# A change to a kernel

A Trainium2 kernel in Tile. Each change is traced through the code before it is run; then its result is given, and at the end why.

## The inputs

From the reference program:

~~~python
kernel_name = 'mk_seq_preln_d2_jaxref_r8_1abd85'
~~~

The reference program's inputs, by name, type and shape:

~~~text
L0_attn_z: float32 [2, 1024, 128]
L0_attn_wq: float32 [128, 64]
L0_attn_wk: float32 [128, 64]
L0_attn_wv: float32 [128, 64]
L0_attn_fcq_w: float32 [64, 1024]
L0_attn_fcq_b: float32 [1024]
L0_attn_fck_w: float32 [64, 1024]
L0_attn_fck_b: float32 [1024]
L0_attn_fcv_w: float32 [64, 1024]
L0_attn_fcv_b: float32 [1024]
L0_attn_fco_w: float32 [1024, 128]
L0_attn_fco_b: float32 [128]
L0_ffn_router_w: float32 [8, 128]
L0_ffn_up_proj: float32 [8, 128, 256]
L0_ffn_down_proj: float32 [8, 128, 128]
L1_attn_W_kv_down: float32 [128, 128]
L1_attn_W_k_up: float32 [128, 128]
L1_attn_W_v_up: float32 [128, 128]
L1_attn_W_q: float32 [128, 128]
L1_attn_W_q_rope: float32 [128, 32]
L1_attn_W_k_rope: float32 [128, 32]
L1_attn_W_o: float32 [128, 128]
L1_ffn_Wr1: float32 [128, 32]
L1_ffn_br1: float32 [32]
L1_ffn_Wr2: float32 [32, 8]
L1_ffn_br2: float32 [8]
L1_ffn_Ws1: float32 [128, 512]
L1_ffn_bs1: float32 [512]
L1_ffn_Ws2: float32 [512, 128]
L1_ffn_bs2: float32 [128]
L1_ffn_We1: float32 [8, 128, 512]
L1_ffn_be1: float32 [8, 512]
L1_ffn_We2: float32 [8, 512, 128]
L1_ffn_be2: float32 [8, 128]
~~~

## The kernel

This version passes the check below. Parts that the changes do not touch are left out, as marked.

~~~python
import math
from contextlib import ExitStack
from itertools import chain
import concourse.bass as bass
import concourse.tile as tile
from concourse import mybir
from concourse.bass_types import dram_disjoint_views
from concourse._compat import with_exitstack
from concourse.masks import make_identity
F32 = mybir.dt.float32
I32 = mybir.dt.int32
U32 = mybir.dt.uint32
AF = mybir.ActivationFunctionType
ALU = mybir.AluOpType
AX = mybir.AxisListType
ET = mybir.EngineType
P = 128
C = 128
NB = 2
T = 1024
NT = T // P
QB = 512
NQB = T // QB
TPB = QB // P
EPS = 1e-5
NEG = -1e30
H0, D0 = 16, 64
H1, D1, DR = 16, 8, 32
NE = 8
NI = 4
def sorted_tiles(nt):
    return (2 * nt * 128 - NE) // 128 + NE
NS = sorted_tiles(NT)
AHEAD = 7
UP_AHEAD = 3
def bc(ap, shape):
    return ap.to_broadcast(list(shape))
@with_exitstack
def two_layers(ctx, tc, a, out):
    nc = tc.nc
    const = ctx.enter_context(tc.tile_pool(name="const", bufs=1))
    psum = {}
    def enter_psum(stack, ns, nt, na):
        for k, bufs in (("s", ns), ("t", nt), ("a", na)):
            psum[k] = stack.enter_context(tc.tile_pool(name=f"ps{k}", bufs=bufs, space=bass.MemoryType.PSUM))
    small = ctx.enter_context(tc.tile_pool(name="small", bufs=4))
    def wide():
        return psum["s"].tile([P, 2 * QB], F32, tag="s", name="ps_s")
    def bank():
        return psum["t"].tile([P, QB], F32, tag="t", name="ps_t")
    def acc_bank():
        return psum["a"].tile([P, QB], F32, tag="a", name="ps_a")
    def load(pool, name, shape, src, eng):
        t = pool.tile(list(shape), F32, tag=name, name=name)
        eng.dma_start(out=t if len(src.shape) == 2 else t.rearrange("p (a b) -> p a b", b=src.shape[-1])
                      if len(shape) == 2 else t, in_=src)
        return t
    xs = []
    for b in range(NB):
        xb = const.tile([P, NT, C], F32, tag=f"x{b}", name=f"x{b}")
# ... lines 61 to 64 left out
    ident = const.tile([P, P], F32, tag="ident", name="ident")
    make_identity(nc, ident)
    ones_row = const.tile([1, P], F32, tag="ones_row", name="ones_row")
    nc.vector.memset(ones_row, 1.0)
    eps_col = const.tile([P, 1], F32, tag="eps_col", name="eps_col")
    nc.vector.memset(eps_col, EPS)
    neg_half = const.tile([P, 1], F32, tag="neg_half", name="neg_half")
    nc.vector.memset(neg_half, -0.5)
    late0 = ctx.enter_context(ExitStack())
    f0w = late0.enter_context(tc.tile_pool(name="f0w", bufs=1, side="right"))
    enter_psum(ctx, 2, 3, 1)
    def root(r, v, gap=1):
        n = r.shape[1]
        w, z = [small.tile([P, NT], F32, tag=f"rt{k}", name=f"rt{k}", bufs=1)[:, :n] for k in range(2)]
        nc.vector.tensor_scalar(w, v, EPS, None, ALU.add)
        nc.gpsimd.tensor_tensor(r, w, bc(neg_half, [P, n]), ALU.pow)
        for _ in range(gap):
            yield
        nc.vector.tensor_tensor(z, r, r, ALU.mult)
        nc.vector.tensor_tensor(z, z, w, ALU.mult)
        nc.vector.tensor_scalar(z, z, -0.5, 1.5, ALU.mult, ALU.add)
        nc.vector.tensor_tensor(r, r, z, ALU.mult)
    def shift(mv, rstd):
        nm = small.tile([P, NT], F32, tag="shift", name="shift", bufs=2)[:, :rstd.shape[1]]
        nc.vector.scalar_tensor_tensor(nm, mv[:, :, 0], -1.0, rstd, ALU.mult, ALU.mult)
        return nm
    def layernorm_steps(b, pool, got, bufs=2, tag="lnT", first=False, gap=1):
        xb = xs[b]
        stats = small.tile([P, NT, 6], F32, tag="bnst", name="bnst", bufs=2)
        mv = small.tile([P, NT, 2], F32, tag="bnmv", name="bnmv", bufs=2)
# ... lines 95 to 99 left out
        rstd = small.tile([P, NT], F32, tag="rstd", name="rstd", bufs=2)
# ... lines 101 to 107 left out
        lnT = pool.tile([C, T], F32, tag=tag, name=tag, bufs=bufs)
        got.append(lnT)
        ys = []
        for n in range(NT // 2 + 1):
# ... lines 112 to 116 left out
            if n < NT // 2:
                for t in (2 * n, 2 * n + 1):
                    y = small.tile([P, C], F32, tag="lny", name="lny", bufs=4)
# ... lines 120 to 126 left out
    def picks(lg, nt, softmax_of_top, hots, gates):
        shape = [P, nt, NE]
        rank = rank3[:, :nt, :]
        def t3(tag):
            return small.tile([P, NT, NE], F32, tag=tag, name=tag, bufs=1)[:, :nt, :]
        def t2(tag):
            return small.tile([P, NT, 1], F32, tag=tag, name=tag, bufs=1)[:, :nt, :]
# ... lines 134 to 142 left out
        def pick(values, tag, hot):
            m, r = t2(f"r_m{tag}"), t2(f"r_k{tag}")
            eq = t3("r_eq")
            nc.vector.tensor_reduce(m[:, :, 0], values, AX.X, ALU.max)
            nc.vector.tensor_tensor(eq, values, bc(m, shape), ALU.is_equal)
            nc.vector.tensor_tensor(eq, eq, rank, ALU.mult)
            nc.vector.tensor_reduce(r[:, :, 0], eq, AX.X, ALU.max)
            nc.vector.tensor_tensor(hot, eq, bc(r, shape), ALU.is_equal)
            return m
        m1 = pick(pr, "1", hots[0])
        yield
        rest = t3("r_rest")
        nc.vector.scalar_tensor_tensor(rest, hots[0], -2.0, pr, ALU.mult, ALU.add)
        m2 = pick(rest, "2", hots[1])
        yield
        den = t2("r_den")
# ... lines 159 to 170 left out
    def gates0(b, got):
# ... lines 172 to 174 left out
        lg = small.tile([P, NT, NE], F32, tag="r_lg", name="r_lg", bufs=1)
        nc.vector.tensor_copy(lg, ps[:, :NT * NE].rearrange("p (t e) -> p t e", e=NE))
        yield
        hot1, hot2 = [small.tile([P, NT, NE], F32, tag=f"r_h{k}", name=f"r_h{k}", bufs=1) for k in (1, 2)]
        g1, g2 = [small.tile([P, NT, 1], F32, tag=f"r_g{k}", name=f"r_g{k}", bufs=1) for k in (1, 2)]
        yield from picks(lg, NT, False, [hot1, hot2], [g1, g2])
        shape = [P, NT, NE]
        gate = small.tile(shape, F32, tag="gate0", name="gate0", bufs=NB)
# ... lines 183 to 186 left out
    def route0(b, pool, tag, bufs, got, gap):
        yield from layernorm_steps(b, pool, got, bufs, tag, gap=gap)
        yield
        yield from gates0(b, got)
# ... lines 191 to 219 left out
    def places(hots, got):
# ... lines 221 to 223 left out
        hot = small.tile([P, NT, NE], F32, tag="s_hot", name="s_hot", bufs=1)[:, :nt, :]
        nc.vector.tensor_tensor(hot, hots[:, 0], hots[:, 1], ALU.add)
        below = f1.tile([P, QB], F32, tag="r1", name="below")[:, :P]
# ... lines 227 to 233 left out
        both = small.tile([P, 2, NT, NE], F32, tag="s_pos", name="s_pos", bufs=1)[:, :, :nt, :]
        nc.vector.tensor_copy(both, ps[:, :2 * n].rearrange("p (k t e) -> p k t e", k=2, e=NE))
        pos, upto_tile = both[:, 0], both[:, 1]
        for t in range(1, nt):
            nc.vector.tensor_tensor(upto_tile[:, t, :], upto_tile[:, t, :], upto_tile[:, t - 1, :], ALU.add)
# ... lines 239 to 242 left out
        wide_e = small.tile(square, F32, tag="s_sq", name="s_sq", bufs=1)
        tiles = small.tile([P, NE], F32, tag="s_tl", name="s_tl", bufs=1)
        upto = small.tile([P, 1, NE], F32, tag="s_up", name="s_up", bufs=1)
# ... lines 246 to 249 left out
        base = small.tile([P, 1, NE], F32, tag="s_bs", name="s_bs", bufs=1)
# ... lines 251 to 253 left out
        rows = small.tile([P, 2 * NT], F32, tag="s_rw", name="s_rw", bufs=1)[:, :2 * nt].rearrange("p (k t) -> p k t", k=2)
# ... lines 255 to 257 left out
        ge = small.tile([1, NS, NE], F32, tag="s_ge", name="s_ge", bufs=1)[:, :ns, :]
        ef = small.tile([1, NS], F32, tag="s_ef", name="s_ef", bufs=1)[:, :ns]
        ei = small.tile([1, NS], I32, tag="s_ei", name="s_ei", bufs=2)[:, :ns]
# ... lines 261 to 264 left out
    def tokens_of(rows, gates, got):
# ... lines 266 to 269 left out
        ge = f1.tile([P, QB], F32, tag="r1", name="ge")[:, :n * (ns + 1)].rearrange("p (n s) -> p n s", n=n)
        nc.vector.tensor_tensor(ge, bc(rows.unsqueeze(2), [P, n, ns + 1]),
                                bc(steps128[:, :, :ns + 1], [P, n, ns + 1]), ALU.is_ge)
        low = small.tile([P, 2 * NT], F32, tag="s_lo", name="s_lo", bufs=1)[:, :n]
# ... lines 274 to 276 left out
        tile_hot = a1.tile([P, 2 * QB], F32, tag="hs", name="hot")[:, :2 * n * ns].rearrange("p (n o s) -> p n o s", n=n, o=2)
# ... lines 278 to 284 left out
        place_hot = f1.tile([P, 2 * NT, P], F32, tag="place_hot", name="place_hot")
# ... lines 286 to 290 left out
        at = bank()
# ... lines 292 to 294 left out
        atT = f1.tile([P, QB], F32, tag="r1", name="atT")[:2 * ns, :P]
        nc.scalar.copy(atT, at[:2 * ns, :P])
        yield
        at = bank()
        nc.tensor.transpose(at[:, :2 * ns], atT, ident[:2 * ns, :2 * ns])
        gate = small.tile([P, NS], F32, tag="s_gt", name="s_gt", bufs=NB)[:, :ns]
        nc.scalar.copy(gate, at[:, ns:2 * ns])
        row = at[:, :ns]
        idx = small.tile([P, NS], F32, tag="s_ix", name="s_ix", bufs=2)[:, :ns]
        nc.vector.scalar_tensor_tensor(idx, row, 0.0, nobody[:, :ns], ALU.is_equal, ALU.mult)
        to = small.tile([P, NS], U32, tag="s_to", name="s_to", bufs=NB)[:, :ns]
        nc.vector.scalar_tensor_tensor(to, row, -1.0, idx, ALU.add, ALU.add)
        idx = small.tile([P, NS], F32, tag="s_ix", name="s_ix", bufs=2)[:, :ns]
        nc.vector.tensor_scalar(idx, row, float(T), -float(T), ALU.is_gt, ALU.mult)
        nc.vector.scalar_tensor_tensor(idx, row, -1.0, idx, ALU.add, ALU.add)
        token = small.tile([P, NS], U32, tag="s_id", name="s_id", bufs=NB)[:, :ns]
        nc.vector.tensor_scalar(token, idx, 0.0, None, ALU.max)
        got += [token, to, gate]
    zero = const.tile([P, 1], F32, tag="zero", name="zero")
    nc.gpsimd.memset(zero, 0.0)
    routed0 = {0: [], 1: []}
    with ExitStack() as st:
        w0 = st.enter_context(tc.tile_pool(name="w0", bufs=1))
        a0 = st.enter_context(tc.tile_pool(name="a0", bufs=1))
        dr = st.enter_context(tc.tile_pool(name="dr0", bufs=2, space=bass.MemoryType.DRAM))
        NP = H0 // 2
        wqk = load(w0, "wqk", [C, 2 * D0], a["wqk"], nc.scalar)
        wv = load(w0, "wv", [C, D0], a["wv"], nc.scalar)
        fcqk = w0.tile([P, H0 * D0], F32, tag="fcqk", name="fcqk")
# ... lines 324 to 330 left out
        scaled_bq = w0.tile([P, NP], F32, tag="scaled_bq", name="scaled_bq")
# ... lines 332 to 334 left out
        steps128 = const.tile([P, 1, NS + 1], F32, tag="steps128", name="steps128")
        before = const.tile([P, NE, NE], F32, tag="before", name="before")
        nth = const.tile([1, NS], F32, tag="nth", name="nth")
# ... lines 338 to 345 left out
        def latents(b):
# ... lines 347 to 349 left out
            zqk = a0.tile([P, T], F32, tag="zqk", name="zqk", bufs=2)
            zv = a0.tile([P, NT, D0], F32, tag="zv", name="zv", bufs=2)
# ... lines 352 to 363 left out
        def output_weights():
            fcvT = w0.tile([P, NP, D0], F32, tag="fcvT", name="fcvT")
# ... lines 366 to 379 left out
        def output_bias():
            ps = bank()
            for j in range(NP):
                nc.tensor.matmul(ps[:1, :C], bias["v"][:, j:j + 1], fco[:, j, :],
                                 start=(j == 0), stop=(j == NP - 1))
            row = w0.tile([1, C], F32, tag="obrow", name="obrow")
            nc.vector.tensor_tensor(row, ps[:1, :C], fco_b, ALU.add)
            ps = bank()
            nc.tensor.matmul(ps[:, :C], ones_row, row, start=True, stop=True)
            full = w0.tile([P, C], F32, tag="obias", name="obias")
            nc.vector.tensor_copy(full, ps[:, :C])
            return full
        pairs = {}
        def project_qk(b, pr, n):
            if n == 0:
                qk = a0.tile([P, 2, T], F32, tag="qk", name="qk", bufs=2)
                pairs[b, pr] = qk
            qk = pairs[b, pr]
            z, cols = lat[b][0], slice(n * QB, (n + 1) * QB)
            got = [acc_bank(), bank()]
            for h in range(2):
                rows = slice(h * D0, (h + 1) * D0)
                nc.tensor.matmul(got[h], fcqk[rows, pr * P:(pr + 1) * P], z[rows, cols], start=True, stop=True)
            for h, (scale, add) in enumerate(((1.0 / math.sqrt(D0), scaled_bq), (1.0, bias["k"]))):
                nc.scalar.activation(qk[:, h, cols], got[h], AF.Identity, bias=add[:, pr:pr + 1], scale=scale)
        units = [(b, pr, qt) for b in range(NB) for pr in range(NP) for qt in range(NT)]
        N = len(units)
        probs, probsT, sums, recips, accs, aoTs = {}, {}, {}, {}, {}, {}
        def scores(i):
            b, pr, qt = units[i]
            qk = pairs[b, pr]
            s = [wide(), wide()]
            for n in range(2):
                for h in range(2):
                    rows = slice(h * D0, (h + 1) * D0)
                    nc.tensor.matmul(s[h][:, n * QB:(n + 1) * QB], qk[rows, 0, qt * P:(qt + 1) * P],
                                     qk[rows, 1, n * QB:(n + 1) * QB], start=True, stop=True)
            return s
        def maximum(s):
            nmx = small.tile([P, 1], F32, tag="nmx", name="nmx", bufs=4)
            p = a0.tile([P, T], F32, tag="p", name="p", bufs=4)
            nc.vector.tensor_tensor_reduce(p, s, bc(zero, [P, T]), -1.0, 3e38, ALU.add, ALU.min, nmx)
            return p, nmx
        def exponentials(i, moved):
            b, pr, qt = units[i]
            if qt == 0:
                sums[b, pr] = small.tile([P, 2, NT], F32, tag="ssum0", name="ssum0", bufs=3)
            ssum = sums[b, pr]
            probs[i] = []
            for h, (p, nmx) in enumerate(moved):
                nc.scalar.activation(p, p, AF.Exp, bias=nmx, scale=-1.0, accum_out=ssum[:, h, qt:qt + 1])
                probs[i].append(p)
        def reciprocals(key):
            rs = small.tile([P, 2, NT], F32, tag="rs0", name="rs0", bufs=2)
            nc.vector.reciprocal(rs, sums.pop(key))
            return rs
        def scale(key, rs):
# ... lines 437 to 439 left out
            rows = small.tile([2 * NT, P], F32, tag="rsT0", name="rsT0", bufs=2)
            nc.scalar.copy(rows, ps[:2 * NT, :P])
            r = a0.tile([P, T], F32, tag="recip", name="recip", bufs=2)
            flat = dr.tile([2, T], F32, tag="flat", name="flat")
# ... lines 444 to 448 left out
        def fill(i, h):
            ps = [bank(), bank()]
            for k in range(NT):
                for r in range(2):
                    rows = slice(r * 64, (r + 1) * 64)
                    nc.tensor.transpose(ps[r][:, k * 64:(k + 1) * 64], probs[i][h][rows, k * P:(k + 1) * P],
                                        ident[rows, rows])
            return ps
        def evict(i, h, ps, copy):
            for r in range(2):
                copy(probsT[i][h][:, :, r * 64:(r + 1) * 64], ps[r].rearrange("p (j q) -> p j q", q=64))
        def values(i):
# ... lines 461 to 471 left out
            if qt % TPB == TPB - 1:
                if (pr, qt) == (0, TPB - 1):
                    aoTs[b] = a0.tile([P, NP, T], F32, tag="aoT", name="aoT", bufs=2)
                nb = qt // TPB
                nc.vector.tensor_copy(aoTs[b][:, pr, nb * QB:(nb + 1) * QB], acc)
        def project_out(b, t0, nt, js):
            ps = bank()
            for q in range(nt):
                t = t0 + q
                for j in js:
                    nc.tensor.matmul(ps[:, q * C:(q + 1) * C], aoTs[b][:, j, t * P:(t + 1) * P], wout[:, j, :],
                                     start=(j == js[0]), stop=(j == js[-1]))
            xv = xs[b][:, t0:t0 + nt, :].rearrange("p t c -> p (t c)")
            nc.vector.tensor_tensor(xv, ps[:, :nt * C], xv, ALU.add)
        with tc.manual_schedule(engines={ET.PE, ET.DVE, ET.Activation}):
# ... lines 487 to 491 left out
            wout = w0.tile([P, NP, C], F32, tag="wout", name="wout")
            extra = [latents(1), output_weights()]
            routing = route0(0, f0w, "lnT", 1, routed0[0], 1)
            temp = [lambda: a0.tile([P, T], F32, tag="pT", name="h0", bufs=6)[:, :QB],
                    lambda: a0.tile([P, T], F32, tag="p", name="o0", bufs=4)[:, :QB]]
            experts = experts0(0, routed0[0], temp)
            for i in range(N + 3):
                s = scores(i) if i < N else None
                if 1 <= i <= N:
                    probsT[i - 1] = [a0.tile([P, NT, P], F32, tag="pT", name="pT", bufs=6) for _ in range(2)]
# ... lines 502 to 512 left out
                if i >= N:
                    if i == N + 1:
                        scale(done, rs)
                        for t0 in (0, TPB):
                            project_out(NB - 1, t0, TPB, range(NP - 1))
                    experts(i < N + 2)
                    continue
                b, pr, qt = units[i]
# ... lines 521 to 538 left out
    w1 = ctx.enter_context(tc.tile_pool(name="w1", bufs=1))
    wkv = load(w1, "wkv", [C, C], a["w_kv_down"], nc.sync)
    wqk1 = {}
    for k in "qk":
        w = w1.tile([C, 3, 2, 64], F32, tag=f"w{k}1", name=f"w{k}1")
# ... lines 544 to 551 left out
    wo1 = w1.tile([H1 * D1, 2, C], F32, tag="wo1", name="wo1")
# ... lines 553 to 555 left out
    cosT = w1.tile([P, T], F32, tag="cosT", name="cosT")
    sinT = w1.tile([P, T], F32, tag="sinT", name="sinT")
    hmask = w1.tile([P, 4], F32, tag="hmask", name="hmask")
# ... lines 559 to 566 left out
    cmask = w1.tile([P, T], F32, tag="cmask", name="cmask")
    nc.gpsimd.memset(cmask[:, :T - P], 0.0)
    nc.sync.dma_start(out=cmask[:, T - P:], in_=a["c_causal"])
    a1 = ctx.enter_context(tc.tile_pool(name="a1", bufs=1))
    vx = a1.tile([P, NT, 4, 104], F32, tag="vx", name="vx")
    nc.gpsimd.memset(vx, 0.0)
    qTs, kTs, ckvs, qms = {}, {}, {}, {}
    def prepare(b):
        got = []
        yield from layernorm_steps(b, a1, got, 1, gap=1 if b else 5)
        lnT = got[0]
        def latents():
            ckvs[b] = a1.tile([C, T], F32, tag="ckv", name="ckv")
            for n in range(NQB):
                yield
                cols = slice(n * QB, (n + 1) * QB)
                ps = bank()
                nc.tensor.matmul(ps, wkv, lnT[:, cols], start=True, stop=True)
                nc.scalar.copy(ckvs[b][:, cols], ps)
        def rotated(k, src, scale, keep, bufs):
            w = wqk1[k].rearrange("c m o d -> c m (o d)")
            keep[b] = o = [a1.tile([P, T], F32, tag=f"{k}{g}", name=f"{k}{g}", bufs=bufs) for g in range(2)]
            for n in range(NQB):
                cols = slice(n * QB, (n + 1) * QB)
                rot = a1.tile([P, QB], F32, tag="rot", name="rot", bufs=2)
# ... lines 592 to 598 left out
        def queries():
            yield from rotated("q", lnT, 1.0 / math.sqrt(D1 + DR), qTs, 1)
# ... lines 601 to 606 left out
    def mask_queries(b, qt):
        qm = a1.tile([P, 8, P], F32, tag="qm", name="qm", bufs=2)
        for g in range(2):
            nc.gpsimd.tensor_tensor(qm[:, g * 4:(g + 1) * 4, :],
                                    bc(qTs[b][g][:, qt * P:(qt + 1) * P].unsqueeze(1), [P, 4, P]),
                                    bc(hmask.unsqueeze(2), [P, 4, P]), ALU.mult)
        qms[b, qt] = qm
    def spread_values(b):
        for n in range(NQB):
            ps = bank()
            for q in range(TPB):
                t = n * TPB + q
                nc.tensor.matmul(ps[:, q * P:(q + 1) * P], ckvs[b][:, t * P:(t + 1) * P], wv1,
                                 start=True, stop=True)
            for h in range(4):
                nc.vector.tensor_copy(vx[:, n * TPB:(n + 1) * TPB, :, h * 32:h * 32 + D1],
                                      ps.rearrange("p (t g h d) -> p t g h d", t=TPB, g=4, d=D1)[:, :, :, h, :])
    with tc.manual_schedule(engines={ET.PE, ET.DVE, ET.Activation, ET.Pool}):
        temp[:] = [lambda: a1.tile([P, 2 * T], F32, tag="pT", name="h0", bufs=2)[:, :QB],
                   lambda: a1.tile([P, 2 * T], F32, tag="p", name="o0", bufs=2)[:, :QB]]
        routing = route0(1, a1, "k0", 2, routed0[1], 5)
        while experts():
            for _ in range(2):
                next(routing, None)
# ... lines 631 to 633 left out
        left = 0
        experts = experts0(1, routed0[1], temp)
        experts()
        while experts():
            for _ in range(2):
                left += next(steps, 1) is None
# ... lines 640 to 644 left out
    w2 = ctx.enter_context(tc.tile_pool(name="w2", bufs=1, side="right"))
# ... lines 646 to 650 left out
    bs1h = w2.tile([P, NI], F32, tag="bs1h", name="bs1h")
# ... lines 652 to 657 left out
    f1 = ctx.enter_context(tc.tile_pool(name="f1", bufs=1, side="right"))
    dr1 = ctx.enter_context(tc.tile_pool(name="dr1", bufs=1, space=bass.MemoryType.DRAM))
    normed, results, views = [], [], []
    for b in range(NB):
        normed.append(dr1.tile([T, C], F32, tag="normed", name="normed", bufs=NB))
        results.append(nc.dram_tensor(f"results{b}", (2 * T + NS * P, C), F32).ap())
        views.append(dram_disjoint_views(results[b], NS))
    upper = load(w2, "upper", [P, P], a["c_causal"], nc.gpsimd)
    ones = w2.tile([P, P], F32, tag="ones", name="ones")
    nc.gpsimd.memset(ones, 1.0)
    number = w2.tile([P, 2, NT], F32, tag="number", name="number")
    nc.gpsimd.iota(number, [[T, 2], [P, NT]], base=1, channel_multiplier=1, allow_small_or_imprecise_dtypes=True)
    place = w2.tile([P, P], F32, tag="place", name="place")
    nc.gpsimd.iota(place, [[1, P]], base=0, channel_multiplier=0, allow_small_or_imprecise_dtypes=True)
    nobody = w2.tile([P, NS], F32, tag="nobody", name="nobody")
    nc.gpsimd.iota(nobody, [[P, NS]], base=2 * T + 1, channel_multiplier=1, allow_small_or_imprecise_dtypes=True)
    ys, norms, hots, gains, rows_of, tiles_of = {}, {}, {}, {}, {}, {}
    def route1(b, t0, nt, tag_y, tag_n):
        if t0 == 0:
            y = a1.tile([P, T], F32, tag=tag_y, name="y1", bufs=1 if tag_y == "ckv" else 2)
            ys[b] = y.rearrange("p (t c) -> p t c", c=C)
            norms[b] = a1.tile([C, T], F32, tag=tag_n, name="lnT1", bufs=1 if tag_n == "lnT" else 2)
            gains[b] = small.tile([P, 2, NT], F32, tag="s_g", name="s_g", bufs=NB)
            hots[b] = small.tile([P, 2, NT, NE], F32, tag="s_h", name="s_h", bufs=NB)
        y, lnT = ys[b], norms[b]
        tiles = slice(t0, t0 + nt)
        cols = slice(t0 * P, (t0 + nt) * P)
        n = nt * P
        mv = small.tile([P, NT, 2], F32, tag="bnmv", name="bnmv", bufs=2)
        stats = small.tile([P, NT, 6], F32, tag="bnst", name="bnst", bufs=2)
        for t in range(t0, t0 + nt):
            nc.vector.bn_stats(stats[:, t, :], xs[b][:, t, :])
            nc.vector.bn_aggr(mv[:, t, :], stats[:, t, :])
        yield
        rstd = small.tile([P, NT], F32, tag="rstd", name="rstd", bufs=2)[:, tiles]
        yield from root(rstd, mv[:, tiles, 1], 2 if nt == 1 else 1)
        nm = shift(mv[:, tiles], rstd)
        for q in range(nt):
            nc.scalar.activation(y[:, t0 + q, :], xs[b][:, t0 + q, :], AF.Identity, bias=nm[:, q:q + 1],
                                 scale=rstd[:, q:q + 1])
        yield
        ps = bank()
        for q in range(nt):
            t = t0 + q
            nc.tensor.transpose(ps[:, q * P:(q + 1) * P], y[:, t, :], ident)
        nc.scalar.copy(lnT[:, cols], ps[:, :n])
        if nt > 1:
            nc.sync.dma_start(out=normed[b][t0 * P:(t0 + nt) * P, :].rearrange("(t p) c -> p t c", p=P),
                              in_=y[:, tiles, :])
        nc.gpsimd.tensor_tensor(xs[b][:, tiles, :], xs[b][:, tiles, :], bc(bs2.unsqueeze(1), [P, nt, C]), ALU.add)
        yield
        r1 = f1.tile([P, QB], F32, tag="r1", name="r1")
        nc.vector.memset(r1[32:33, :n], 1.0)
        ps = bank()
        nc.tensor.matmul(ps[:32, :n], wr1, lnT[:, cols], start=True, stop=True)
        nc.vector.tensor_scalar(r1[:32, :n], ps[:32, :n], br1, 0.0, ALU.add, ALU.max)
        yield
        ps = bank()
        for q in range(nt):
            nc.tensor.matmul(ps[:, q * NE:(q + 1) * NE], r1[:33, q * P:(q + 1) * P], wr2, start=True, stop=True)
        logits = small.tile([P, NT, NE], F32, tag="r_lg", name="r_lg", bufs=1)[:, :nt, :]
        nc.vector.tensor_copy(logits, ps[:, :nt * NE].rearrange("p (t e) -> p t e", e=NE))
        yield from picks(logits, nt, True, [hots[b][:, k, tiles, :] for k in range(2)],
                         [gains[b][:, k, tiles].unsqueeze(2) for k in range(2)])
        yield
    def send1(b, nt):
        got = []
        yield from places(hots[b][:, :, :nt], got)
        rows, tiles_of[b] = got
        yield
        got = []
        yield from tokens_of(rows, gains[b][:, :, :nt], got)
        rows_of[b] = got
        yield
    def biased1(ps, bias):
        h = f1.tile([P, NI * P], F32, tag="h1", name="h1", bufs=3)
        nc.vector.tensor_tensor(h.rearrange("p (f t) -> p f t", f=NI), ps.rearrange("p (f t) -> p f t", f=NI),
                                bc(bias.unsqueeze(2), [P, NI, P]), ALU.add)
        th = f1.tile([P, NI * P], F32, tag="th1", name="th1", bufs=1)
        nc.scalar.activation(th, h, AF.Tanh, scale=0.5)
        return h, th
    def hidden1(h, th):
        nc.vector.scalar_tensor_tensor(h, th, 1.0, h, ALU.add, ALU.mult)
        return h
    def expert_weights(e):
        w = f1.tile([C, NI * P], F32, tag="we1", name="we1", bufs=UP_AHEAD + 1)
        nc.sync.dma_start(out=w, in_=a["we1"][bass.ds(e, 1)].rearrange("e c d -> (e c) d"))
        return w
    def experts1(b, nt, early):
# ... lines 747 to 749 left out
        def fetch(s):
            if s < ns:
                got[s] = f1.tile([P, C], F32, tag="back", name="back", bufs=AHEAD + 1)
                nc.gpsimd.indirect_dma_start(
                    out=got[s], out_offset=None, in_=normed[b][:nt * P, :],
                    in_offset=bass.IndirectOffsetOnAxis(ap=token[:, s:s + 1], axis=0))
        def numbers(s0):
            n = min(TPB, ns - s0)
            _, v = nc.values_load_multi_w_load_instructions(
                tiles_of[b][:, s0:s0 + n], engines={ET.SP, ET.PE, ET.DVE}, min_val=0, max_val=NE - 1,
                skip_runtime_bounds_check_because="a count that is limited to NE - 1")
            for s in range(s0, s0 + n):
                vals[s] = v[s - s0]
        def first(s):
            if s < ns:
                if s % TPB == 0:
                    numbers(s)
                up[s] = expert_weights(vals[s])
# ... lines 768 to 773 left out
        for i in range(-1, ns + 3):
# ... lines 775 to 800 left out
            if 2 <= i <= ns + 1:
                o[j] = f1.tile([P, C], F32, tag="o1", name="o1", bufs=6)
                nc.vector.scalar_tensor_tensor(o[j], ps[:, :C], 0.5, be2[:, bass.ds(vals[j] * C, C)],
                                               ALU.mult, ALU.add)
            for q in range(0 if i < 0 else i + 2, min(i + 3, ns)):
                xT[q] = f1.tile([C, P], F32, tag="xT1", name="xT1", bufs=3)
                nc.scalar.copy(xT[q], ps[:, (2 + q % 2) * C:(3 + q % 2) * C])
    def all_experts1(b, t):
        gate = small.tile([P, 2, NE], F32, tag="gate1", name="gate1", bufs=1)
# ... lines 810 to 814 left out
        for i in range(NE + 3):
# ... lines 816 to 828 left out
            if 2 <= i <= NE + 1:
# ... lines 830 to 834 left out
                o[e] = f1.tile([P, C], F32, tag="o1", name="o1", bufs=6)
                nc.vector.scalar_tensor_tensor(o[e], ps[:, :C], 0.5, be2[:, e * C:(e + 1) * C], ALU.mult, ALU.add)
            yield
    def store(b, t0, nt):
        rows = slice(t0 * P, (t0 + nt) * P)
        nc.sync.dma_start(out=out[b, rows, :].rearrange("(t p) c -> p t c", p=P), in_=xs[b][:, t0:t0 + nt, :])
    def combine1(b, nt, wait):
        for _ in range(wait):
            yield
        z = a1.tile([P, 2, NT, C], F32, tag="pT", name="z", bufs=2)
        groups = [(t0, min(TPB, nt - t0)) for t0 in range(0, nt, TPB)]
        for t0, n in groups:
            for k in range(2):
                rows = k * T + t0 * P
                nc.sync.dma_start(out=z[:, k, t0:t0 + n], in_=results[b][rows:rows + n * P, :].rearrange("(t p) c -> p t c", p=P))
        for _ in range(4):
            yield
        for t0, n in groups:
            yield
            xv = xs[b][:, t0:t0 + n, :]
            for k in range(2):
                nc.vector.tensor_tensor(xv, z[:, k, t0:t0 + n], xv, ALU.add)
            store(b, t0, n)
    def shared1(b, n):
        cols = slice(n * QB, (n + 1) * QB)
        xv = xs[b][:, n * TPB:(n + 1) * TPB, :].rearrange("p t c -> p (t c)")
        begun = None
        def end():
            h, th = begun
            nc.vector.scalar_tensor_tensor(h, th, 1.0, h, ALU.add, ALU.mult)
        for i2 in range(NI // 2):
            hs = a1.tile([P, 2 * QB], F32, tag="hs", name="hs").rearrange("p (i n) -> p i n", i=2)
            for i in (0, 1):
                if i:
                    end()
                f = 2 * i2 + i
                x, h = bank(), hs[:, i, :]
                nc.tensor.matmul(x, ws1[:, f * P:(f + 1) * P], norms[b][:, cols], start=True, stop=True)
                nc.scalar.activation(h, x, AF.Identity, bias=bs1[:, f:f + 1])
                th = a1.tile([P, QB], F32, tag="rot", name="ths", bufs=2)
                nc.scalar.activation(th, x, AF.Tanh, bias=bs1h[:, f:f + 1], scale=0.5)
                begun = h, th
                yield
            end()
            yield
            ps = bank()
            for q in range(TPB):
                for i in (0, 1):
                    nc.tensor.matmul(ps[:, q * C:(q + 1) * C], hs[:, i, q * P:(q + 1) * P], ws2[:, 2 * i2 + i, :],
                                     start=(i == 0), stop=(i == 1))
            nc.vector.scalar_tensor_tensor(xv, ps, 0.5, xv, ALU.mult, ALU.add)
            yield
    with ExitStack():
        units = [(b, qt, pr) for b in range(NB) for qt in range(NT) for pr in range(8)]
        N = len(units)
        probs, probsT, sums, recips, accs, outs = {}, {}, {}, {}, {}, {}
        def short(i):
            return i < N and units[i][1] < TPB
        def scores(i):
            b, qt, pr = units[i]
            nk = (qt + 1) * P
            if short(i):
                both = wide()
                s = [both[:, h * QB:(h + 1) * QB] for h in range(2)]
            else:
                s = [wide(), wide()]
            for n in range((nk + QB - 1) // QB):
                w = min(QB, nk - n * QB)
                for h in range(2):
                    rows = slice(h * 64, h * 64 + 64)
                    nc.tensor.matmul(s[h][:, n * QB:n * QB + w], qms[b, qt][rows, pr, :],
                                     kTs[b][pr // 4][rows, n * QB:n * QB + w], start=True, stop=True)
            return s
        def maximum(i, s, to):
            nk = (units[i][1] + 1) * P
            nmx = small.tile([P, 1], F32, tag="nmx", name="nmx", bufs=4)
            nc.vector.tensor_tensor_reduce(to[:, :nk], s[:, :nk], cmask[:, T - nk:], -1.0, 3e38,
                                           ALU.add, ALU.min, nmx)
            return nmx
        def maxima(i, s):
            if short(i):
                return s, [maximum(i, s[h], s[h]) for h in range(2)]
            p = a1.tile([P, 2, T], F32, tag="p", name="p", bufs=2)
            return [p[:, h, :] for h in range(2)], [maximum(i, s[h], p[:, h, :]) for h in range(2)], p
        def exponentials(i, s, nmx, p=None):
            b, qt, pr = units[i]
            nk = (qt + 1) * P
            if pr == 0:
                sums[b, qt] = small.tile([P, H1], F32, tag="ssum1", name="ssum1", bufs=2)
            if p is None:
                p = a1.tile([P, 2, T], F32, tag="p", name="p", bufs=2)
            probs[i] = p
            for h in range(2):
                head = pr // 4 * 8 + h * 4 + pr % 4
                nc.scalar.activation(p[:, h, :nk], s[h][:, :nk], AF.Exp, bias=nmx[h], scale=-1.0,
                                     accum_out=sums[b, qt][:, head:head + 1])
        def blocks(i):
            return [(h, j) for h in range(2) for j in range(units[i][1] + 1)]
        def fill(i, f):
            ps = [bank(), bank()]
            for c, (h, j) in enumerate(blocks(i)[8 * f:8 * f + 8]):
                for r in range(2):
                    rows = slice(r * 64, (r + 1) * 64)
                    nc.tensor.transpose(ps[r][:, c * 64:(c + 1) * 64], probs[i][rows, h, j * P:(j + 1) * P],
                                        ident[rows, rows])
            return ps
        def evict(i, f, r, ps, copy):
            n = min(8, len(blocks(i)) - 8 * f)
            copy(probsT[i][:, 8 * f:8 * f + n, r * 64:(r + 1) * 64],
                 ps[r][:, :n * 64].rearrange("p (j q) -> p j q", q=64))
        def reciprocals(key):
            full = small.tile([P, H1 + H1 // 2, D1], F32, tag="rsw1", name="rsw1", bufs=1)
            total = sums.pop(key)
            nc.vector.reciprocal(full[:, :H1, :], bc(total.unsqueeze(2), [P, H1, D1]))
            nc.vector.reciprocal(full[:, H1:, :], bc(total[:, :H1 // 2].unsqueeze(2), [P, H1 // 2, D1]))
            return full.rearrange("p h d -> p (h d)")
        def spread(key, full):
            ps = bank()
            for k in range(2):
                nc.tensor.matmul(ps[:, k * P:(k + 1) * P], full[:, k * 64:k * 64 + P], ident, start=True, stop=True)
            r = small.tile([P, 2 * P], F32, tag="recip1", name="recip1", bufs=1)
            nc.scalar.copy(r, ps[:, :2 * P])
            recips[key] = r
        def values(i):
            b, qt, pr = units[i]
            if pr == 0:
                accs[b, qt] = acc_bank()
            acc = accs[b, qt]
            for j in range(qt + 1):
                for h in range(2):
                    g = pr // 4 * 2 + h
                    k = j % 2
                    to = (g + 2 * k) % 4
                    nc.tensor.matmul(acc[to * 32:(to + 1) * 32, k * P:(k + 1) * P],
                                     vx[:, j, g, pr % 4 * 24:pr % 4 * 24 + 32], probsT[i][:, h * (qt + 1) + j, :],
                                     start=(pr % 4 == 0 and j < 2), stop=(pr % 4 == 3 and j + 2 > qt))
            del probsT[i]
            if pr == 7:
                n = min(2, qt + 1) * P
                aoT = small.tile([H1 * D1, 2 * P], F32, tag="ao1", name="ao1", bufs=1)
                nc.vector.tensor_tensor(aoT[:, :n], acc[:, :n], recips.pop((b, qt))[:, :n], ALU.mult)
                outs[b, qt] = aoT
        def project_out(b, qt):
            ps = bank()
            aoT = outs.pop((b, qt))
            for k in range(min(2, qt + 1)):
                nc.tensor.matmul(ps[:, :C], aoT[:, k * P:(k + 1) * P], wo1[:, k, :], start=(k == 0),
                                 stop=(k == min(1, qt)))
            xv = xs[b][:, qt, :]
            nc.vector.tensor_tensor(xv, ps[:, :C], xv, ALU.add)
        with tc.manual_schedule(engines={ET.PE, ET.DVE, ET.Activation, ET.Pool}):
            steps = prepare(1)
            experts = experts1(0, NT, AHEAD)
            last = N // 2 + 8 * (NT - 1) + 3
            side = [(N // 2 + 3, route1(0, 0, TPB, "ckv", "lnT")), (0, route1(0, TPB, TPB, "ckv", "lnT")),
                    (0, send1(0, NT)), (0, shared1(0, 0)), (0, shared1(0, 1)),
                    (N // 2 + 8 * TPB + 3, route1(1, 0, TPB, "k0", "k1")),
                    (last, route1(1, TPB, 3, "k0", "k1")), (0, send1(1, NT - 1))]
            def work(i):
                while side and i >= side[0][0] and next(side[0][1], N) is not None:
                    side.pop(0)
            issued, ended = {}, None
            def issue(i):
                s = scores(i)
                issued[i] = maxima(i, s)
            for i in range(N + 3):
                ends = units[i - 1][:2] if 1 <= i <= N and units[i - 1][2] == 7 else None
                ahead = short(i) and short(i + 1)
                if i < N and i not in issued:
                    if ahead:
                        issue(i)
                    else:
                        s = scores(i)
                if ahead:
                    issue(i + 1)
                if ended:
                    spread(*ended)
                ended = None
                if 1 <= i <= N:
                    probsT[i - 1] = a1.tile([P, 2 * NT, P], F32, tag="pT", name="pT", bufs=2)
                    ps = fill(i - 1, 0)
                    if not short(i - 1):
                        for r in range(2):
                            evict(i - 1, 0, r, ps, nc.scalar.copy)
                if i < N:
                    if i in issued:
                        exponentials(i, *issued.pop(i))
                    else:
                        exponentials(i, *maxima(i, s))
                if 1 <= i <= N and short(i - 1):
                    evict(i - 1, 0, 0, ps, nc.vector.tensor_copy)
                    evict(i - 1, 0, 1, ps, nc.scalar.copy)
                if ends:
                    ended = ends, reciprocals(ends)
                if i >= last:
                    work(i)
                if 2 <= i <= N + 1:
                    values(i - 2)
                    if units[i - 2] == (0, NT - 1, 7):
                        spread_values(1)
                if 1 <= i <= N and not short(i - 1):
                    ps = fill(i - 1, 1)
                    for r in range(2):
                        evict(i - 1, 1, r, ps, nc.vector.tensor_copy)
                probs.pop(i - 1, None)
                if i >= 3 and units[i - 3][2] == 7:
                    project_out(*units[i - 3][:2])
                work(i)
                if i >= N // 2 + 8 * TPB and i % 2:
                    next(experts, None)
                if i < N:
                    b, qt, pr = units[i]
                    if b == 0 and qt >= 2 and (i % 2 or qt >= NT - 2) and (left > 6 or (qt, pr) >= (NT - 2, 3)):
                        next(steps, None)
                        left -= 1
                    if (b, qt, pr) == (0, NT - 1, 4):
                        for _ in steps:
                            pass
                    if qt + 1 < NT and pr == 0:
                        mask_queries(b, qt + 1)
                    elif b + 1 < NB and (qt, pr) == (NT - 1, 5):
                        mask_queries(b + 1, 0)
            def run(*steps):
                return any([next(g, N) is None for g in steps])
            half, rest = shared1(1, 0), chain(route1(1, NT - 1, 1, "k0", "k1"), shared1(1, 1))
            while side:
                work(N)
                run(experts) or run(half)
                run(rest)
            after = experts1(1, NT - 1, 1)
            for _ in range(AHEAD):
                run(after)
                run(experts) or run(half) or run(rest)
            while run(experts):
                run(after)
            combining = combine1(0, NT, 6)
            while run(after):
                run(half) or run(rest)
                run(combining)
            while run(half) or run(rest):
                pass
            dense, combining = all_experts1(1, NT - 1), combine1(1, NT - 1, 0)
            while run(combining, dense):
                pass
            store(1, NT - 1, 1)
def _arrays(i):
    import numpy as np
    def row(v):
        return np.asarray(v).reshape(1, -1)
    def rotary(w):
        w = np.asarray(w)
        return [w, w[:, DR // 2:], w[:, :DR // 2]]
    def heads_and_rotary(w, r):
        w = np.asarray(w)
        return np.stack([np.concatenate([w[:, g * 64:(g + 1) * 64], *rotary(r)], 1) for g in range(2)])
    a0 = {k: np.asarray(i[f"L0_attn_{k}"]) for k in
          ("z", "wq", "wk", "wv", "fcq_w", "fcq_b", "fck_w", "fck_b", "fcv_w", "fcv_b", "fco_w", "fco_b")}
    f1 = {k: np.asarray(i[f"L1_ffn_{k}"]) for k in
          ("Wr1", "br1", "Wr2", "br2", "Ws1", "bs1", "Ws2", "bs2", "We1", "be1", "We2", "be2")}
    a = {
        "x": a0["z"], "wqk": np.concatenate([a0["wq"], a0["wk"]], 1), "wv": a0["wv"],
        "fco_w": a0["fco_w"], "fco_b": row(a0["fco_b"]),
        "router_w": np.asarray(i["L0_ffn_router_w"]).T,
        "up_proj": i["L0_ffn_up_proj"], "down_proj": i["L0_ffn_down_proj"],
        "w_kv_down": i["L1_attn_W_kv_down"], "w_v_up": i["L1_attn_W_v_up"], "w_o": i["L1_attn_W_o"],
        "wk1": heads_and_rotary(i["L1_attn_W_k_up"], i["L1_attn_W_k_rope"]),
        "wq1": heads_and_rotary(i["L1_attn_W_q"], i["L1_attn_W_q_rope"]),
        "wr1": f1["Wr1"], "br1": f1["br1"].reshape(-1, 1),
        "wr2": np.concatenate([f1["Wr2"], row(f1["br2"])], 0),
        "ws1": f1["Ws1"], "bs1": f1["bs1"].reshape(NI, P).T, "ws2": f1["Ws2"], "bs2": f1["bs2"].reshape(-1, 1),
        "we1": f1["We1"], "be1": f1["be1"].reshape(NE, NI, P).transpose(2, 0, 1),
        "we2": f1["We2"], "be2": f1["be2"],
    }
    for k in "qkv":
        a[f"fc{k}"] = np.concatenate([a0[f"fc{k}_w"], row(a0[f"fc{k}_b"])], 0)
    f = np.float32
    inv_freq = (f(1.0) / f(10000.0) ** (np.arange(0, DR, 2, dtype=f) / f(DR))).astype(f)
    angle = np.outer(np.arange(T, dtype=f), inv_freq).astype(f).T
    cos, sin = np.cos(angle), np.sin(angle)
    a["c_rope"] = np.concatenate([cos, cos, -sin, sin], 0).astype(f)
    hmask = np.zeros((64 + DR, 8), f)
    for h in range(8):
        hmask[h * D1:(h + 1) * D1, h] = 1.0
    hmask[64:] = 1.0
    a["c_hmask"] = hmask
    a["c_causal"] = np.triu(np.full((P, P), NEG, f), 1)
    a["c_rank"] = np.broadcast_to(np.arange(NE, 0, -1).astype(f), (P, NT, NE))
    return {k: np.ascontiguousarray(v) for k, v in a.items()}
def kernel(**inputs):
    import concourse.bacc as bacc
    from concourse.bass_utils import run_bass_kernel_spmd
    nc = bacc.Bacc("TRN2", target_bir_lowering=False, num_devices=1)
    arrays = _arrays(inputs)
    aps = {k: nc.dram_tensor(f"in_{k}", v.shape, mybir.dt.from_np(v.dtype), kind="ExternalInput").ap()
           for k, v in arrays.items()}
    out = nc.dram_tensor("out_x", (NB, T, C), F32, kind="ExternalOutput").ap()
    with tile.TileContext(nc) as tc:
        two_layers(tc, aps, out)
    r = run_bass_kernel_spmd(nc, [{f"in_{k}": v for k, v in arrays.items()}], core_ids=[0])
    return r.results[0]["out_x"]
~~~

## The check

Each version is built for the chip and then run in the instruction-level simulator with its race detector on. The run must end, and the outputs must be finite and agree with the reference within bounds. A version can fail by a data race, a semaphore race, a deadlock, NaN or inf, wrong values, a read of memory that it has not written, or a refusal by the build. The simulator fills memory that was never written with NaN and refuses most reads of bytes that still belong to an earlier tile. Tile gives a tile its slot at its first write; tiles of one tag take their slots in the order in which the code first writes them, while other ready work may be reordered; a deadlock over slots is found when the kernel is built.

## Change 1, to the kernel above

~~~diff
--- before.py
+++ after.py
@@ -1057,19 +1057,23 @@
             def run(*steps):
                 return any([next(g, N) is None for g in steps])
             half, rest = shared1(1, 0), chain(route1(1, NT - 1, 1, "k0", "k1"), shared1(1, 1))
+            k = 0
             while side:
                 work(N)
-                run(experts) or run(half)
+                if k % 2 == 0:
+                    run(experts)
                 run(rest)
+                k += 1; print('side', k)
             after = experts1(1, NT - 1, 1)
             for _ in range(AHEAD):
                 run(after)
-                run(experts) or run(half) or run(rest)
+                print('ah', run(experts) or run(half) or run(rest))
             while run(experts):
+                print('both')
                 run(after)
             combining = combine1(0, NT, 6)
             while run(after):
-                run(half) or run(rest)
+                print('h', run(half) or run(rest))
                 run(combining)
             while run(half) or run(rest):
                 pass
~~~

### Trace

1. The hunks, in order.
- `k = 0` and `k += 1; print('side', k)`: host-side Python counter and build-time print.
- `if k % 2 == 0: run(experts)` replaces `run(experts) or run(half)`: `experts` advances on alternate trips, and `half` does not advance in this loop. This moves the work on tags `back`, `we1`, `h1`, `th1`, `xT1`, `o1` (f1), `hs`, `rot` (a1) and the PSUM tag `t` against the other work.
- `print('ah', run(experts) or run(half) or run(rest))`: the same call, printed.
- `print('both')` and `print('h', ...)`: print only.
No shape, bank count, semaphore or operand changes.

2. Is `k` rebound under some closure? `k` is already a local of `two_layers` (`for k in "qk"`). The visible helpers that use `k` bind their own: `for k in range(2)`, `rotated(k, ...)`, comprehensions. `any([...])` evaluates its generators once, so each print keeps the same advance.

3. Does `while side` still end? `work(N)` is called every trip and advances `side[0][1]`; nothing it calls depends on `experts` or `half`. The number of trips, n, is unchanged. `run(rest)` also stays once per trip, so `send1(1, ...)` and `route1(1, NT - 1, 1, ...)` interleave exactly as before, including the shared single-slot `r1` tag and the `r_*` tags.

4. Counts for `experts`. ns = (2048 - 8)//128 + 8 = 23, and `range(-1, ns + 3)` gives i = -1..25, 27 trips, plus a prelude whose lines are left out. N = 128, and `i >= N // 2 + 8 * TPB and i % 2` gives i = 97, 99, ..., 129: 17 steps before the side loop. With a one-step prelude, about 11 remain. Before the change n were spent in the loop; now ceil(n/2) are. For n = 4, the rest after the loop grows from 7 to 9; for n = 8, from 3 to 7.

5. Can `back` deadlock, with `AHEAD + 1` = 8 slots, because `after` now starts while `experts` is further from its end? After 17 steps `experts` is near i = 14 or 15, so with a lookahead of 7 its last fetch, s = 22, falls at or near the start of the side loop. While `after` starts, `experts` mostly consumes one tile per step and `after` can fetch one per step. The outstanding count starts at 7 or less and stays within the 8 slots. Even a late `experts` fetch would wait only for a tile whose PE use does not depend on that fetch. The exact fetch placement is left out; the printed sizes give no cycle.

6. Does the `both` loop enter new overlap? At most about 11 - 7 = 4 trips run there. For n = 4 that is `experts` i = 24 and 25 against the first steps of `after` past its seven. The tail of `experts` needs only `o1` (6 slots) and its scatter, because stage `2 <= i <= ns + 1` ends at 24. The start of `after` writes `xT1` (3 slots) and weights (`we1`, 4 slots). The oldest holders in these tags belong to `experts` and are consumed earlier, so first-write order agrees with use order. The old code also carried the loop `while run(experts): run(after)`.

7. `hs` has one slot (a1 has `bufs=1`) and is held across yields by `shared1`. Could `half` and the `shared1(1, 1)` in `rest` now interleave, each waiting for the other? `half` no longer runs in the side loop, so overlap there with the `hot` tile of `tokens_of` only shrinks. Afterwards every call is `run(half) or run(rest)`, which exhausts `half` first. Trouble needs `rest` already inside `shared1` when `half` starts. `route1` with nt = 1 takes 1 + 2 + 1 + 1 + 1 + at least 2 + 1 = 9 or more yields. From i = 123 there are two `work` calls per trip, 16 steps before the side loop, so n is small unless the left-out `places` and `tokens_of` yield many times. This remains the one residual risk.

8. Is any work dropped? `combining` is rebound after the loops. `combine1(0, NT, 6)` yields 6 + 4 + 2 = 12 times, so 13 calls finish it. `after` has ns = (1792 - 8)//128 + 8 = 21, 25 main trips plus its prelude; 7 to 11 steps are spent before `while run(after)`, leaving at least 14 trips even with a one-step prelude. The store for b = 0 is emitted. `half` and `rest` are drained by `while run(half) or run(rest)`, and `experts` by its own loop.

9. Values and races: the operations are the same; additions into `xs[1]` by `half` and `rest` touch disjoint tile ranges, and Tile orders dependent accesses by its own semaphores. Floating-point order per element is unchanged.

10. Weighing: the prints are harmless, and the slower `experts` shifts work later without losing any. The riskiest access is the shared `back`/`we1` rotation while `after` starts, closed by the early end of fetching under `if s < ns`. Possible slot deadlock over `hs` or `back` ranks next. The forecast is a pass.

Verdict before the run: it passes the check (chance of passing: 75 in 100).

### Result

The version passed the check.

## Why change 1 passed

A near version deadlocked:

~~~text
DeadlockException: Deadlock detected!
Tile hs_18421 (needed by I-18424, InstActivation from kernel.py::873) is waiting for a slot of tag 'hs' (without tag= or offset=, a tile's tag is its name) of pool 'a1' (bufs=1); all of that tag's slots are held by hot_18408.
Tile ps_t_18458 (needed by I-18459, InstMatmult from kernel.py::796) is waiting for a slot of tag 't' of pool 'pst' (bufs=3); all of that tag's slots are held by ps_t_18422, ps_t_18433, ps_t_18447.
[cut]
~~~

From that version to this one:

~~~diff
--- before.py
+++ after.py
@@ -1061,6 +1061,5 @@
             while side:
                 work(N)
-                run(half) or run(experts)
-                if k % 2:
+                if k % 2 == 0:
                     run(experts)
                 run(rest)
@@ -1069,5 +1068,5 @@
             for _ in range(AHEAD):
                 run(after)
-                run(experts) or run(half) or run(rest)
+                print('ah', run(experts) or run(half) or run(rest))
             while run(experts):
                 print('both')
~~~

The tag `hs` of pool `a1` has one slot. Two users share it: `tile_hot = a1.tile([P, 2 * QB], F32, tag="hs", name="hot")` in `tokens_of`, and the `hs` tile of `shared1`. The side loop drains `send1(1, NT - 1)`, which runs `tokens_of`.

The near version also called `run(half) or run(experts)` there, so `shared1(1, 0)` issued its activation while `hot_18408` was live. The message names that wait: `hs_18421` needs the slot of `hot_18408`. All three `t` banks were held as well, one of them `ps_t_18422`, likely `x` of that `shared1` step. ScalarE is under the manual schedule, so work queued behind the blocked activation likely included what `hot` or a bank needed to be released; the cut message does not show every link.

This version keeps `half` out of `while side`, with only `if k % 2 == 0: run(experts)` there. `half` starts after `send1` has issued everything, including the reads of `hot`. In the kernel before the change, `run(experts) or run(half)` reached `half` only once `experts` was spent, which likely did not happen in that loop. The rule, one holder per slot under a fixed issue order, comes from the code and the message.

On a chip. No chip run of this version is shown, and a pass in the simulator leaves that open.

The trace in hindsight. The forecast was right. Step 7 decided it: "`half` no longer runs in the side loop", so overlap with `hot` on `hs` only shrinks; the near version's message is that overlap. One clause of step 6 is false: the tail of `experts` does not need only `o1` and its scatter, since at i = 24 the stage `2 <= i <= ns + 1` still reads `ps[:, :C]`, so it also needs a PSUM tile, likely one of the three `t` banks that the near version ran out of. Recounts agree: 23 and 21 tiles, 17 early steps, 27 and 25 trips, at least 9 yields of `route1`, 12 of `combine1`.

Step 10 ranked `back`/`we1` above `hs`, whereas the near version broke on `hs` and the banks. Steps 5 and 6 rested on left-out lines of `experts1`: fetch placement, prelude length and release order were assumed. The pass settles that neither those tags nor `rest` already inside `shared1` blocks this build; how many side trips occur remains unshown.

To carry over. When generators are interleaved differently under a manual schedule, list the single-slot tags that two of them share, here `hs` for `hot` and `shared1`, and check that one finishes issuing its reads before the other's first write.
